# A change to a kernel

A Trainium2 kernel in raw Bass. Each change is traced through the code before it is run; then its result is given, and at the end why.

## The inputs

From the reference program:

~~~python
kernel_name = 'mk_conv_seq_d2_conv_nchw64_60dc70'
~~~

The reference program's inputs, by name, type and shape:

~~~text
x: float32 [2, 64, 512, 512]
L0_conv_conv_w: float32 [64, 64]
L0_conv_conv_b: float32 [64]
L0_conv_ln_w: float32 [64]
L0_conv_ln_b: float32 [64]
L1_conv_w1: float32 [64, 64, 20, 20]
~~~

## The kernel

This version passes the check below. Parts that the changes do not touch are left out, as marked.

~~~python
import numpy as np
import concourse.bass as bass
from concourse import mybir
from contextlib import ExitStack
N = 512
C = 64
NIMG = 2 * C
LOW = 259
MAIN = 256
REM = LOW - MAIN
TAPS = 8
CH = 4
BAND = 67
WIN = 96
RG = 16
NRG = NIMG // RG
MODES = 20
KC = 2 * MODES
UP = 66
RING = 16
PRE = 10
BIAS_ROW = 96
TINY = 1e-25
KEEP = 129
WIDE = 2 * KEEP
FREQ = MODES + 1
SB = 2 * FREQ
HALF = FREQ
FIRST = 16
OUTS = 4
SIZE = 46000
FIFTH = 80
GM = 8
# ... lines 34 to 37 left out
    lo = rec_lo
    hi = (rec_lo * np.array([-1.0, 1.0] * 4))[::-1]
# ... lines 40 to 93 left out
def stacked(v):
    bits = v.astype(np.float32).view(np.uint32)
    high = ((bits + 0x800) & np.uint32(0xFFFFF000)).view(np.float32).astype(np.float64)
    low = v - high
    gap = np.zeros((1, v.shape[1]))
    return np.concatenate([high, low[:HALF], gap, high, low[HALF:], gap])
def gauss():
    x = np.arange(-4, 5, dtype=np.float64)
    g = np.exp(-0.5 * x * x)
    return g / g.sum()
def up_start(m):
    return [0, 64, 129, LOW - UP][m]
def build(nc, x, conv_wt, conv_b, ln_w, ln_b, w_modes, k, out):
    fp32 = mybir.dt.float32
    ALU = mybir.AluOpType
    ACT = mybir.ActivationFunctionType
    AX = mybir.AxisListType
# ... lines 111 to 113 left out
    low_dram = nc.dram_tensor("low_scratch", (NIMG, LOW + 2, LOW), fp32).ap()
    f_dram = nc.dram_tensor("f_scratch", (N, KC, NIMG), fp32).ap()
    m_dram = nc.dram_tensor("m_scratch", (MODES, MODES, 2, C), fp32).ap()
    mb_dram = nc.dram_tensor("mb_scratch", (2, MODES, MODES, 2, C), fp32).ap()
    ctx = ExitStack()
    with ctx:
        sem = lambda name: ctx.enter_context(nc.semaphore(name))
        arena_t = ctx.enter_context(nc.sbuf_tensor("arena", [128, SIZE], fp32))
        upr = ctx.enter_context(nc.sbuf_tensor("upr", [128, CH, 128], f32r))
        rh = [ctx.enter_context(nc.sbuf_tensor(f"rh{i}", [128, CH, 2, 128], f32r)) for i in range(2)]
        rl = [ctx.enter_context(nc.sbuf_tensor(f"rl{i}", [128, CH, 2, 128], f32r)) for i in range(2)]
        hsyn = ctx.enter_context(nc.sbuf_tensor("hsyn", [128, N], f32r))
        wsyn = ctx.enter_context(nc.sbuf_tensor("wsyn", [128, WIDE], f32r))
        blk = [ctx.enter_context(nc.sbuf_tensor(f"blk{i}", [128, 2, 64], f32r)) for i in range(2)]
        ust = [ctx.enter_context(nc.sbuf_tensor(f"ust{i}", [128, N], f32r)) for i in range(2)]
        psum = ctx.enter_context(nc.psum_tensor("banks", [128, 8, 512], fp32))
        top = [0]
        def carve(*shape):
            n = int(np.prod(shape))
            v = arena_t[:, top[0]:top[0] + n]
            top[0] += n + n % 2
            assert top[0] <= SIZE, top[0]
            if len(shape) == 1:
                return v
            names = "abcd"[:len(shape)]
            return v.rearrange(f"p ({' '.join(names)}) -> p {' '.join(names)}",
                               **{c: s for c, s in zip(names[1:], shape[1:])})
        def spread(ap, dims):
            return bass.AP(tensor=ap.tensor, offset=ap.offset, ap=[ap.ap[0]] + [list(d) for d in dims])
        wmix = carve(128)
# ... lines 144 to 153 left out
        wt, lnw_bc, lnb_bc, cb_bc, sgn, rec_w, bias_c = (carve(C) for _ in range(7))
        bias_row = carve(C, 2)
        sums = carve(4)
        zero = carve(CH, N - WIDE)
        xs = [carve(CH, N) for _ in range(2)]
# ... lines 159 to 184 left out
        top[0] = keep_top
        w_ring = [carve(FIFTH, C) for _ in range(3)]
        top[0] = max(top[0], keep_top + CH * KC * 128)
        xm, xn, sp, sm = (carve(MODES, MODES) for _ in range(4))
        assert top[0] <= p2_top
        top[0] = p2_top
# ... lines 191 to 198 left out
        mneg = carve(8, C)
        top[0] = keep_top + 3 * FIFTH * C
        low_top = top[0]
        bb = carve(SB, NIMG)
        assert top[0] <= p2_top
        top[0] = keep_top + 2800
        hilo = carve(SB, NIMG)
        ot = [carve(CH, WIDE) for _ in range(OUTS)]
        assert top[0] <= low_top
# ... lines 208 to 211 left out
        const_in = sem("const_in")
        prep = sem("prep")
        zeroed = sem("zeroed")
        zero_out = sem("zero_out")
# ... lines 216 to 218 left out
        r_f = sem("r_f")
        r_sq = sem("r_sq")
        r_nd = sem("r_nd")
        r_rec = sem("r_rec")
        r_low = sem("r_low")
# ... lines 224 to 255 left out
        ft_in = [[sem(f"ft_in{i}_{j}") for j in range(2)] for i in range(CH)]
        spec = sem("spec")
        flip = sem("flip")
        pair_in = sem("pair_in")
        pm = sem("pm")
        w_in = [sem(f"w_in{i}") for i in range(5)]
        mode_done = sem("mode_done")
        diag_done = sem("diag_done")
        diag_out = [sem(f"diag_out{i}") for i in range(2)]
        syn_in = sem("syn_in")
        bb_zero = sem("bb_zero")
        mb_out = sem("mb_out")
        bb_in = sem("bb_in")
        split = sem("split")
        split_v = sem("split_v")
        tables = sem("tables")
        ust_done = sem("ust_done")
        mk_in = sem("mk_in")
        chan = sem("chan")
        blk_done = sem("blk_done")
        u_done = sem("u_done")
        u_copied = sem("u_copied")
        o_done = sem("o_done")
        ov_done = sem("ov_done")
        oa_done = sem("oa_done")
        o_out = [sem(f"o_out{i}") for i in range(OUTS)]
        NCONST = 9
        GROUPS = N // 2
        ITER = GROUPS // 4
        MIXES = GROUPS - 4
        def on(n, end=GROUPS):
            return not isinstance(n, int) or 0 <= n < end
        bank = lambda b: psum[:, b, :]
        block = ctx.enter_context(nc.Block())
        def upper(h):
            j = ((h * 2 + 1) * LOW + N) // (2 * N)
            return j % RING, (j + 1) % RING
        def rev(t, kind):
            if kind == 0:
                return bass.AP(tensor=t.tensor, offset=t.offset + MODES - 1, ap=[t.ap[0], [-1, MODES - 1]])
            if kind == 1:
                return bass.AP(tensor=t.tensor, offset=t.offset + MODES * (MODES - 1), ap=[t.ap[0], [-MODES, MODES - 1], [1, 1]])
            return bass.AP(tensor=t.tensor, offset=t.offset + MODES * MODES - 1, ap=[t.ap[0], [-MODES, MODES - 1], [-1, MODES - 1]])
        def load_pair(queue, s, src):
            for b in range(2):
                v = src.rearrange("p a b -> p (a b)")
                queue.dma_start(pair[b][64 * s:64 * s + 64, :], v[b:b + 127:2, :]).then_inc(pair_in, 16)
        def store_modes(queue, v, e):
            dst = m_dram.rearrange("a c b o -> (a c) b o")[FIFTH * v + e:FIFTH * v + FIFTH:GM, :, :].rearrange("g b o -> b g o")
            queue.dma_start(dst, diag[v % 2][2 * e:2 * e + 2, :, C * e:C * e + C]).then_inc(diag_out[v % 2], 16)
        def load_blocks(queue, parts):
            for even, odd in parts:
                for ga, gb, sh in ((0, 0, 0), (1, 1, 0), (1, 0, 1), (0, 1, 1)):
                    p, c = (odd if ga else even) + sh, FREQ * gb + sh
                    queue.dma_start(bb[p:p + MODES, c:c + MODES, :],
                                    mb_dram[min(ga + gb + sh, 1)].rearrange("a c b o -> c a (b o)")).then_inc(bb_in, 16)
        def load_const(queue, dst, src, done):
            n = src.shape[1]
            queue.dma_start(arena_t[0:src.shape[0], dst.offset:dst.offset + n], src).then_inc(done, 16)
        @block.sync
        def _(sp_):
            load_const(sp_, dwt_rem[0:6 * RG], k["dwt_rem"], dwt_in)
            for g in range(NRG):
                if g >= 2:
                    sp_.wait_ge(r_z, g - 1)
# ... lines 321 to 325 left out
            def image(n, s, wait):
                if wait is not None:
                    sp_.wait_ge(z_done, wait)
                sp_.dma_start(xs[s], x[bass.ds(n, 1), :, :].rearrange("a (m p) w -> p (a m) w", p=128)).then_inc(x_in[s], 16)
                sp_.dma_start(out[bass.ds(n, 1), :, KEEP:N - KEEP].rearrange("a (m p) w -> p (a m) w", p=128), zero)\
                   .then_inc(zero_out, 16)
# ... lines 332 to 336 left out
            for s in range(2):
                sp_.wait_ge(low_out[s], 16 * NIMG // 2)
                sp_.wait_ge(r_out[s], 3 * 16 * NRG // 2)
            sp_.wait_ge(zero_out, 16 * NIMG)
            sp_.dma_start(pre, low_dram[:, 0:PRE - 1, :]).then_inc(pre_in, 16)
            sp_.dma_start(xt[0], x[:, 0:4, :]).then_inc(xt_in[0], 16)
            sp_.dma_start(srow[0], low_dram[:, PRE - 1:PRE + 1, :]).then_inc(srow_in[0], 16)
            sp_.dma_start(xt[1], x[:, 4:8, :]).then_inc(xt_in[1], 16)
            sp_.dma_start(srow[1], low_dram[:, PRE + 1:PRE + 3, :]).then_inc(srow_in[1], 16)
            sp_.dma_start(arena_t[:, dft_h.offset:dft_h.offset + CH * 2 * MODES * WIN], k["dft_h"]).then_inc(tail_in, 16)
            def load_spectrum(m):
                for cs in range(2):
                    at = cs * MODES * 128
                    sp_.dma_start(ft[:, m, at:at + MODES * 128],
                                  f_dram[128 * m:128 * m + 128, cs * MODES:cs * MODES + MODES, :].rearrange("h k c -> h (k c)"))\
                       .then_inc(ft_in[m][cs], 16)
            def rows(i, last_window=False):
                for q in range(4):
                    n = i * 4 + q
                    s = q // 2
                    if last_window and q == 0:
                        sp_.wait_ge(y_done, GROUPS)
                        load_spectrum(0)
                    if last_window and q in (1, 2):
                        sp_.wait_ge(added, GROUPS)
                        load_spectrum(q)
                    if on(n - 5):
                        sp_.wait_ge(f_copied, n - 4)
                        sp_.dma_start(f_dram[bass.ds(n * 2 - 10, 2), :, :].rearrange("h k c -> k h c"), fs[1 - q % 2][0:KC, :, :])\
                           .then_inc(f_out[1 - q % 2], 16)
                    if q % 2 and on(n + 4):
                        sp_.wait_ge(y_done, n + 1)
                        sp_.dma_start(xt[s], x[:, bass.ds(i * 8 + (8 + 4 * s), 4), :]).then_inc(xt_in[s], 16)
                    if q % 2 and on(n + 4, MIXES):
                        sp_.wait_ge(mixed, n + (PRE + 1))
                        sp_.dma_start(srow[s], low_dram[:, bass.ds(i * 4 + (PRE + 3 + 2 * s), 2), :]).then_inc(srow_in[s], 16)
            rows(0)
            rows(1)
            with sp_.Fori(2, ITER - 2) as i:
                rows(i)
            rows(ITER - 2)
            rows(ITER - 1)
            rows(ITER, True)
            rows(ITER + 1)
            for s in range(2):
                sp_.wait_ge(f_out[s], 16 * GROUPS // 2)
            load_spectrum(CH - 1)
            for v in range(3):
                sp_.wait_ge(spec, v + 1)
                sp_.dma_start(w_ring[v], w_modes[:, FIFTH * v:FIFTH * v + FIFTH, :]).then_inc(w_in[v], 16)
            sp_.wait_ge(spec, CH)
            for dst, src in ((stage, k["syn_h"]), (stage_w, k["syn_w"])):
                sp_.dma_start(dst, src).then_inc(syn_in, 16)
            sp_.wait_ge(flip, 7)
            load_pair(sp_, 0, sp)
            for v in range(5):
                sp_.wait_ge(diag_done, 10 * (v + 1))
                if v < 2:
                    sp_.dma_start(w_ring[v], w_modes[:, FIFTH * (v + 3):FIFTH * (v + 4), :]).then_inc(w_in[v + 3], 16)
                for e in range(GM if v < 4 else GM // 2):
                    store_modes(sp_, v, e)
            sp_.wait_ge(diag_out[0], 16 * GM * 3)
            sp_.wait_ge(diag_out[1], 16 * GM * 2)
            sp_.dma_start(mk[0:100, :, :].rearrange("p a o -> p (a o)"),
                          m_dram.rearrange("a (c r) b o -> (a c) (r b o)", r=4)).then_inc(mk_in, 16)
            sp_.wait_ge(chan, 13)
            for sign, src in enumerate((mbl[0], mneg)):
                sp_.dma_start(mb_dram[sign:sign + 1].rearrange("s a (c r) b o -> (s a c) (r b o)", r=4),
                              src[0:100, :, :].rearrange("p a o -> p (a o)")).then_inc(mb_out, 16)
# ... lines 406 to 408 left out
            def store(n, s):
                sp_.wait_ge(ov_done, n + 1)
                sp_.wait_ge(oa_done, n + 1)
                dst = out[bass.ds(n, 1), :, :].rearrange("a (m p) w -> p (a m) w", p=128)
                for e in range(2):
                    sp_.dma_start(dst[:, :, e * (N - KEEP):e * (N - KEEP) + KEEP], ot[s][:, :, KEEP * e:KEEP * e + KEEP])\
                       .then_inc(o_out[s], 16)
# ... lines 416 to 421 left out
        def _(pool):
            pool.memset(zero, 0.0).then_inc(zeroed, 1)
            pool.memset(wmix, 0.0).then_inc(zeroed, 1)
            for s in range(2):
                pool.memset(rh[s][:, :, :, :].bitcast(fp32), 0.0).then_inc(zeroed, 1)
                pool.memset(rl[s][:, :, :, :].bitcast(fp32), 0.0).then_inc(zeroed, 1)
            pool.memset(eps, 1e-5).then_inc(zeroed, 1)
            for g in range(NRG):
                s = g % 2
                pool.wait_ge(r_rec, g + 1)
                if g >= 2:
                    pool.wait_ge(r_out[s], 48 * (g // 2))
                pool.tensor_tensor(low[s][0:48, 0, :], num[s][0:48, 0, :], rec[s][0:48, 0, :], ALU.mult).then_inc(r_low, 1)
            def product(n, s, reuse):
                pool.wait_ge(rec_done, n + 1)
                if reuse is not None:
                    pool.wait_ge(low_out[s], reuse)
                pool.tensor_tensor(low[s], num[s], rec[s], ALU.mult).then_inc(low_done, 1)
            for s in range(2):
                pool.wait_ge(r_out[s], 24 * NRG)
            product(0, 0, None)
            product(1, 1, None)
            with pool.Fori(1, NIMG // 2) as i:
                product(i * 2, 0, i * 16)
                product(i * 2 + 1, 1, i * 16)
            def window(i):
                for q in range(4):
                    n = i * 4 + q
                    if on(n - 2):
                        v = yp[(q - 2) % 4]
                        pool.wait_ge(rstd_done, n - 1)
                        wide = v.rearrange("p t (o b) -> p t o b", b=2)
                        pool.tensor_tensor(wide, wide, spread(rstd[q % 2], [(2, 8), (0, C), (1, 2)]), ALU.mult).then_inc(vn_done, 1)
                        pool.wait_ge(vn_done, n - 1)
                        pool.tensor_tensor(v, v, spread(lnq, [(0, 8), (1, 128)]), ALU.add).then_inc(vb_done, 1)
            window(0)
            window(1)
            with pool.Fori(2, ITER - 1) as i:
                window(i)
            window(ITER - 1)
            window(ITER)
            pool.wait_ge(pair_in, 64)
            pool.memset(bb, 0.0).then_inc(bb_zero, 1)
            for s in range(2):
                pool.memset(blk[s][:, :, 3 * HALF:].bitcast(fp32), 0.0).then_inc(bb_zero, 1)
            pool.wait_ge(split_v, 2)
            def block_of(n, s, first=False):
                if not first:
                    pool.wait_ge(u_done, n - 1)
                one = hilo[:, :, bass.ds(n, 1)]
                src = lambda dims: bass.AP(tensor=one.tensor, offset=one.offset, ap=[one.ap[0]] + dims)
                pool.tensor_copy(blk[s][:, :, 0:SB], src([[0, 2], [NIMG, SB]])).then_inc(blk_done, 1)
                pool.tensor_copy(blk[s][:, :, SB:3 * HALF], src([[NIMG * HALF, 2], [NIMG, HALF]])).then_inc(blk_done, 1)
            block_of(0, 0, True)
            block_of(1, 1, True)
            for n in range(2, FIRST):
                block_of(n, n % 2)
            pool.wait_ge(split_v, 4)
            with pool.Fori(FIRST // 2, NIMG // 2) as i:
                block_of(i * 2, 0)
                block_of(i * 2 + 1, 1)
        @block.scalar
        def _(act):
            for half in range(2):
                act.dma_start(wt[64 * half:64 * half + 64, :], conv_wt).then_inc(const_in, 16)
            for dst, src in ((lnw_bc, ln_w), (lnb_bc, ln_b), (cb_bc, conv_b)):
                act.dma_start(dst, bass.AP(tensor=src.tensor, offset=0, ap=[[0, 128], [1, C]])).then_inc(const_in, 16)
            act.dma_start(acol, bass.AP(tensor=ln_w.tensor, offset=0, ap=[[1, C], [0, 2], [1, 1]])).then_inc(const_in, 16)
            for dst, name in ((up_w, "up_w"), (up_h, "up_h"), (dft_w, "dft_w")):
                load_const(act, dst, k[name], const_in)
            for g in range(NRG + 2):
                if g < NRG:
                    s = g % 2
                    act.wait_ge(r_z, g + 1)
                    if g >= 2:
                        act.wait_ge(r_f, g - 1)
                    act.activation(zrem[s].rearrange("p m f n -> p (m f n)"), psum[:, s, 0:CH * 96], ACT.Copy).then_inc(r_zc, 1)
                if 1 <= g <= NRG:
                    n = g - 1
                    s = n % 2
                    act.wait_ge(r_f, n + 1)
                    if n >= 2:
                        act.wait_ge(r_nd, 2 * (n - 1))
                    act.activation(hl[s][0:48, 0, :], psum[0:48, 6 + s, 0:LOW], ACT.Copy).then_inc(r_sq, 1)
                    act.activation(sqa[s][0:48, 0, :], psum[0:48, 4 + s, 0:LOW], ACT.Square, scale=10.0).then_inc(r_sq, 1)
                    act.activation(sqb[s][0:48, 0, :], psum[0:48, 6 + s, 0:LOW], ACT.Square, scale=10.0).then_inc(r_sq, 1)
                if g >= 2:
                    n = g - 2
                    s = n % 2
                    act.wait_ge(r_low, n + 1)
                    dst = low_dram[RG * n:RG * n + RG, :, :]
                    act.dma_start(dst[:, MAIN:LOW, :], low[s][0:48, 0, :]).then_inc(r_out[s], 16)
                    for extra in range(2):
                        act.dma_start(dst[:, LOW + extra:LOW + extra + 1, :], low[s][2:48:REM, 0:1, :]).then_inc(r_out[s], 16)
            act.wait_ge(r_nd, 2 * NRG)
            def copy_z(n, s, first=False):
                for m in range(CH):
                    act.wait_ge(z_done, n * 4 + (m + 1))
                    if not first and m == 0:
                        act.wait_ge(lhhl_done, n - 1)
                    act.activation(zs[s][:, m, :], bank(m), ACT.Copy).then_inc(z_copied, 1)
            def squares(n, s, first=False):
                act.wait_ge(lhhl_done, n + 1)
                if not first:
                    act.wait_ge(nd_done, n * 2 - 2)
                act.activation(hl[s], psum[:, 6:8, 0:LOW], ACT.Copy).then_inc(sq_done, 1)
                act.activation(sqa[s], psum[:, 4:6, 0:LOW], ACT.Square, scale=10.0).then_inc(sq_done, 1)
                act.activation(sqb[s], psum[:, 6:8, 0:LOW], ACT.Square, scale=10.0).then_inc(sq_done, 1)
            def store_low(n, s):
                act.wait_ge(low_done, n + 1)
                act.dma_start(low_dram[bass.ds(n, 1), 0:MAIN, :].rearrange("a (t p) w -> p (a t) w", p=128), low[s])\
                   .then_inc(low_out[s], 16)
            copy_z(0, 0, True)
            copy_z(1, 1, True)
            squares(0, 0, True)
            copy_z(2, 0)
            squares(1, 1, True)
            store_low(0, 0)
            with act.Fori(1, NIMG // 2 - 1) as i:
                copy_z(i * 2 + 1, 1)
                squares(i * 2, 0)
                store_low(i * 2 - 1, 1)
                copy_z(i * 2 + 2, 0)
                squares(i * 2 + 1, 1)
                store_low(i * 2, 0)
            copy_z(NIMG - 1, 1)
            squares(NIMG - 2, 0)
# ... lines 549 to 555 left out
            act.activation(upr[:, :, :], up_w, ACT.Copy).then_inc(rhi, 1)
            act.wait_ge(prep, 17)
            def high(row, pair_n, s, half, b):
                act.wait_ge(mixed, row + 1)
                if on(pair_n - 2):
                    act.wait_ge(upped, pair_n - 1)
                act.activation(rh[s][0:UP, :, half, :], psum[0:UP, b, :].rearrange("p (m c) -> p m c", c=128), ACT.Copy)\
                    .then_inc(rhi, 1)
            def ring_pair(pair_n, reuse=None):
                act.wait_ge(upped, pair_n + 1)
                if reuse is not None:
                    act.wait_ge(added, reuse)
                both = psum[:, 5:7, :].rearrange("p k (m r c) -> p (k m) r c", r=2, c=128)
                for r in range(2):
                    slot = (pair_n * 2 + r) % RING
                    act.activation(ring[:, bass.ds(slot, 1), :].rearrange("p a (m c) -> p (a m) c", c=128), both[:, :, r, :], ACT.Copy)\
                        .then_inc(ringed, 1)
# ... lines 573 to 578 left out
            def window(i):
                for q in range(4):
# ... lines 581 to 590 left out
                    if on(n - 2):
                        act.wait_ge(summed, n - 1)
                        if on(n - 4):
                            act.wait_ge(rstd_done, n - 3)
                        act.activation(std[s], var[s], ACT.Sqrt, bias=eps, scale=1.0 / C).then_inc(std_done, 1)
                    if on(n - 1):
                        act.wait_ge(added, n)
                        if on(n - 3):
                            act.wait_ge(summed, n - 2)
                        act.activation(sq[1 - s], yp[(q - 1) % 4], ACT.Square).then_inc(squared, 1)
                    if q == 2 and on(n, MIXES):
                        ring_pair(i * 2 + PRE // 2, reuse)
                    if q == 0 and on(n - 4, MIXES):
                        ring_pair(i * 2 + PRE // 2 - 1, reuse)
                    if on(n - 3):
# ... lines 606 to 616 left out
            window(ITER + 1)
            act.wait_ge(flip, 7)
            load_pair(act, 1, sm)
            for g in range(50):
                act.wait_ge(mode_done, g + 1)
                v = g // 10
                if v >= 2 and g % 10 == 0:
                    act.wait_ge(diag_out[v % 2], 16 * GM * (v // 2))
                act.activation(diag[v % 2][0:16, g % 10, :], psum[0:16, g % 4, :], ACT.Copy).then_inc(diag_done, 1)
# ... lines 626 to 634 left out
            act.wait_ge(bb_in, 16 * 12)
            for lo, hi in ((0, FIRST), (FIRST, NIMG)):
                act.activation(hilo[:, SB // 2:, lo:hi].bitcast(f32r), bb[:, SB // 2:, lo:hi], ACT.Copy).then_inc(split, 1)
            def high_of(n, s):
                act.wait_ge(u_done, n + 1)
                if not (isinstance(n, int) and n < 2):
                    act.wait_ge(o_done, n * 2 - 2)
                act.activation(ust[s][:, :], psum[:, s, :], ACT.Copy).then_inc(u_copied, 1)
            def lower(n, s, round_):
                act.wait_ge(o_done, n * 2 + 2)
                if round_ is not None:
                    act.wait_ge(o_out[s], round_ * 32)
                act.activation(ot[s][:, 2:4, :], psum[:, 4:6, 0:WIDE], ACT.Copy).then_inc(oa_done, 1)
# ... lines 648 to 661 left out
        def _(dve):
            dve.wait_ge(const_in, 16 * NCONST)
            dve.wait_ge(zeroed, 7)
            dve.tensor_scalar(sgn, lnw_bc, 0.0, 2.0, ALU.is_ge, ALU.mult).then_inc(prep, 1)
            dve.scalar_tensor_tensor(rec_w, lnw_bc, -1.0, lnw_bc, ALU.mult, ALU.max).then_inc(prep, 1)
            dve.scalar_tensor_tensor(acol, acol, -1.0, acol, ALU.mult, ALU.max).then_inc(prep, 1)
            dve.tensor_reduce(sums[:, 0:1], wt, axis=AX.X, op=ALU.add).then_inc(prep, 1)
            dve.tensor_reduce(sums[:, 1:2], cb_bc, axis=AX.X, op=ALU.add).then_inc(prep, 1)
            dve.wait_ge(prep, 5)
            dve.tensor_scalar(sgn, sgn, -1.0, None, ALU.add).then_inc(prep, 1)
            dve.tensor_scalar(rec_w, rec_w, TINY, None, ALU.max).then_inc(prep, 1)
            dve.tensor_scalar(acol, acol, TINY, None, ALU.max).then_inc(prep, 1)
            dve.tensor_scalar(sums[:, 2:4], sums[:, 0:2], -1.0 / C, None, ALU.mult).then_inc(prep, 1)
            dve.wait_ge(prep, 9)
            dve.reciprocal(rec_w, rec_w).then_inc(prep, 1)
            dve.wait_ge(prep, 10)
            lnq2 = lnq.rearrange("p (o b) -> p o b", b=2)
            wm2 = wmix.rearrange("p (o b) -> p o b", b=2)
            for b in range(2):
                h = slice(64 * b, 64 * b + 64)
                dve.tensor_tensor(lnq2[:, :, b], lnb_bc, rec_w, ALU.mult)
                dve.scalar_tensor_tensor(bias_row[:, :, b], cb_bc, sums[:, 3:4], sgn, ALU.add, ALU.mult)
                dve.scalar_tensor_tensor(wm2[h, :, b], wt[h, :], sums[h, 2:3], sgn[h, :], ALU.add, ALU.mult).then_inc(prep, 1)
            dve.wait_ge(prep, 12)
            bias = spread(bias_row[BIAS_ROW:BIAS_ROW + 1, :, :], [(0, 8), (1, 128)])
            for s in range(2):
                flat8 = lambda t: t[BIAS_ROW:BIAS_ROW + 1, :, :, :].rearrange("p m r c -> p (m r) c")
                dve.tensor_copy(flat8(rh[s]), bias).then_inc(prep, 1)
                dve.wait_ge(prep, 13 + 2 * s)
                dve.tensor_tensor(flat8(rl[s]), bias, flat8(rh[s]).bitcast(fp32), ALU.subtract).then_inc(prep, 1)
            dve.tensor_copy(sums[:, 0:1], sums[:, 2:3]).then_inc(prep, 1)
            def gate(n, s, lh, hl_v, sa, sb, nu, de, re, squares, nd, done, count, reuse):
                dve.wait_ge(squares, n * 3 + 3)
                if reuse is not None:
                    dve.wait_ge(reuse[0], reuse[1])
                dve.tensor_tensor(nu, lh, hl_v, ALU.add).then_inc(nd, 1)
                dve.scalar_tensor_tensor(de, sa, 1.0 + 1e-6, sb, ALU.add, ALU.add).then_inc(nd, 1)
                dve.wait_ge(nd, n * 2 + 2)
                dve.reciprocal(re, de).then_inc(done, 1)
            for g in range(NRG):
                s = g % 2
                c = lambda t: t[s][0:48, 0, :]
                gate(g, s, psum[0:48, 4 + s, 0:LOW], c(hl), c(sqa), c(sqb), c(num), c(den), c(rec),
                     r_sq, r_nd, r_rec, g, (r_low, g - 1) if g >= 2 else None)
            dve.wait_ge(r_low, NRG)
            def image(n, s, reuse=True):
                gate(n, s, psum[:, 4:6, 0:LOW], hl[s], sqa[s], sqb[s], num[s], den[s], rec[s],
                     sq_done, nd_done, rec_done, n, (low_done, n - 1) if reuse else None)
            image(0, 0, False)
            image(1, 1, False)
            with dve.Fori(1, NIMG // 2) as i:
                image(i * 2, 0)
                image(i * 2 + 1, 1)
            for s in range(2):
                dve.wait_ge(low_out[s], 16 * NIMG // 2)
            def low_part(row, s, half, b):
                dve.wait_ge(rhi, row + 2)
                dve.tensor_tensor(rl[s][0:UP, :, half, :], psum[0:UP, b, :].rearrange("p (m c) -> p m c", c=128),
                                  rh[s][0:UP, :, half, :].bitcast(fp32), ALU.subtract).then_inc(rlo, 1)
            for r in range(PRE):
                low_part(r, r // 2 % 2, r % 2, r % 4)
            def invert(n, s):
                if on(n - 2, GROUPS):
                    dve.wait_ge(std_done, n - 1)
                    if on(n - 4):
                        dve.wait_ge(vn_done, n - 3)
                    dve.reciprocal(rstd[s], std[s]).then_inc(rstd_done, 1)
            def add_row(q, h, hh, slot, f, base):
                o = yp[q].rearrange("p (m h) c -> p m h c", h=2)[:, :, hh, :]
                return dve.scalar_tensor_tensor(
                    o, ring[:, bass.ds(slot, 1), :].rearrange("p a (m c) -> p (a m) c", c=128),
                    up_h[:, bass.ds(h, 1), f:f + 1].rearrange("p a b -> p (a b)"), o if base is None else base[:, :, hh, :],
                    ALU.mult, ALU.add)
# ... lines 735 to 769 left out
            window(ITER)
            dve.wait_ge(spec, CH)
            flat = xm.rearrange("p a b -> p (a b)")
            dve.tensor_scalar(flat, psum[:, 0, 0:400], acol, None, ALU.mult).then_inc(flip, 1)
            dve.wait_ge(flip, 1)
            dve.tensor_copy(xn[:, 0, 0:1], xm[:, 0, 0:1]).then_inc(flip, 1)
            dve.tensor_copy(xn[:, 0, 1:], rev(xm, 0)).then_inc(flip, 1)
            dve.tensor_copy(xn[:, 1:, 0:1], rev(xm, 1)).then_inc(flip, 1)
            dve.tensor_copy(xn[:, 1:, 1:], rev(xm, 2)).then_inc(flip, 1)
            dve.wait_ge(flip, 5)
            dve.tensor_tensor(sp, xm, xn, ALU.add).then_inc(flip, 1)
            dve.tensor_tensor(sm, xm, xn, ALU.subtract).then_inc(flip, 1)
            dve.wait_ge(pair_in, 64)
            for b in range(2):
# ... lines 784 to 788 left out
            dve.tensor_copy(mpad[0:100, :, 4:4 + C], mk[0:100]).then_inc(chan, 1)
            dve.tensor_copy(mpad[0:100, :, 0:4], spread(mk[0:100, :, 0:1], [(C, 8), (0, 4)])).then_inc(chan, 1)
            dve.tensor_copy(mpad[0:100, :, 4 + C:8 + C], spread(mk[0:100, :, C - 1:C], [(C, 8), (0, 4)])).then_inc(chan, 1)
            dve.wait_ge(chan, 3)
            dve.tensor_scalar(mbl[0][0:100], mpad[0:100, :, 0:C], g9[0], None, ALU.mult).then_inc(chan, 1)
            for t in range(1, 9):
                dve.wait_ge(chan, 3 + t)
                dve.scalar_tensor_tensor(mbl[t % 2][0:100], mpad[0:100, :, t:t + C], g9[t], mbl[1 - t % 2][0:100], ALU.mult, ALU.add)\
                   .then_inc(chan, 1)
            dve.wait_ge(chan, 12)
            dve.tensor_scalar(mneg[0:100], mbl[0][0:100], -1.0, None, ALU.mult).then_inc(chan, 1)
            dve.wait_ge(bb_in, 16 * 12)
            lows = slice(64, 64 + SB)
            for t, (lo, hi) in enumerate(((0, FIRST), (FIRST, NIMG))):
                dve.tensor_copy(hilo[:, 0:SB // 2, lo:hi].bitcast(f32r), bb[:, 0:SB // 2, lo:hi]).then_inc(split_v, 1)
                dve.wait_ge(split, t + 1)
                dve.wait_ge(split_v, 2 * t + 1)
                dve.tensor_tensor(hilo[lows, :, lo:hi], bb[lows, :, lo:hi], hilo[lows, :, lo:hi], ALU.subtract).then_inc(split_v, 1)
            def low_of(n, s):
                dve.wait_ge(u_copied, n + 1)
                dve.tensor_tensor(ust[s][lows, :], psum[lows, s, :], ust[s][lows, :].bitcast(fp32), ALU.subtract)\
                   .then_inc(ust_done, 1)
            def upper_half(n, s, round_):
                dve.wait_ge(o_done, n * 2 + 1)
                if round_ is not None:
                    dve.wait_ge(o_out[s], round_ * 32)
                dve.tensor_copy(ot[s][:, 0:2, :], psum[:, 2:4, 0:WIDE]).then_inc(ov_done, 1)
            low_of(0, 0)
            low_of(1, 1)
            for q in range(OUTS):
# ... lines 819 to 829 left out
        def _(pe):
            pe.wait_ge(dwt_in, 16 * 3)
            for g in range(NRG + 1):
                if g < NRG:
                    s = g % 2
                    pe.wait_ge(r_in[s], 16 * (g // 2 + 1))
# ... lines 836 to 841 left out
                if g >= 1:
                    n = g - 1
                    s = n % 2
                    pe.wait_ge(r_zc, n + 1)
                    if n >= 2:
                        pe.wait_ge(r_nd, 2 * (n - 1))
                        pe.wait_ge(r_sq, 3 * (n - 1))
                    for f in range(2):
                        for m in range(CH):
                            ws = min(64 * m, LOW - WIN)
                            last = pe.matmul(psum[0:48, 4 + 2 * f + s, ws:ws + WIN], zrem[s][:, m, 1 - f, :],
                                             dwt_w[:, m, f, :], start=(m == 0), stop=(m == CH - 1), skip_group_check=True)
                    last.then_inc(r_f, 1)
            pe.wait_ge(r_zc, NRG)
            pe.wait_ge(r_sq, 3 * NRG)
            pe.wait_ge(r_nd, 2 * NRG)
            def along_h(n, s, xcount, first=False):
                pe.wait_ge(x_in[s], xcount)
                for c in range(CH):
                    if not first:
                        pe.wait_ge(z_copied, n * 4 + (c - 3))
                    o = psum[:, c, :].rearrange("p (f n) -> p f n", f=2)
                    for m in range(CH):
                        w = min(BAND, MAIN - 64 * m)
                        last = pe.matmul(o[:, :, 64 * m:64 * m + w], xs[s][:, m, 128 * c:128 * c + 128],
                                         dwt_h[:, m, :, 0:w], start=(m == 0), stop=(m == CH - 1), skip_group_check=True)
                    last.then_inc(z_done, 1)
            def along_w(n, s, first=False):
                pe.wait_ge(z_copied, n * 4 + 4)
                if not first:
                    pe.wait_ge(sq_done, n * 3)
                    pe.wait_ge(nd_done, n * 2 - 1)
                for f in range(2):
                    for t in range(2):
                        for m in range(CH):
                            ws = min(64 * m, LOW - WIN)
                            at = MAIN * (1 - f) + 128 * t
                            last = pe.matmul(psum[:, 4 + 2 * f + t, ws:ws + WIN], zs[s][:, m, at:at + 128],
                                             dwt_w[:, m, f, :], start=(m == 0), stop=(m == CH - 1), skip_group_check=True)
                last.then_inc(lhhl_done, 1)
            along_h(0, 0, 16, True)
            along_h(1, 1, 16)
            along_w(0, 0, True)
            along_h(2, 0, 32)
            along_w(1, 1)
            with pe.Fori(1, NIMG // 2 - 1) as i:
                along_h(i * 2 + 1, 1, i * 16 + 16)
                along_w(i * 2, 0)
                along_h(i * 2 + 2, 0, i * 16 + 32)
                along_w(i * 2 + 1, 1)
            along_h(NIMG - 1, 1, NIMG * 8)
            along_w(NIMG - 2, 0)
            along_w(NIMG - 1, 1)
            pe.wait_ge(sq_done, 3 * NIMG)
            pe.wait_ge(nd_done, 2 * NIMG)
            pe.wait_ge(prep, 17)
            def mix(tile, row, b):
                for m in range(CH):
                    last = pe.matmul(psum[0:UP, b, 128 * m:128 * m + 128], tile[:, row, up_start(m):up_start(m) + UP],
                                     wmix, start=True, stop=True)
                last.then_inc(mixed, 1)
            def upsample(p, s):
                pe.wait_ge(rlo, p * 2 + 2)
                if on(p - 1):
                    pe.wait_ge(ringed, p * 2)
                for m in range(CH):
                    for t in (rh, rl):
                        last = pe.matmul(psum[:, 5 + m // 2, 256 * (m % 2):256 * (m % 2) + 256], upr[:, m, :],
                                         t[s][:, m, :, :].rearrange("p r c -> p (r c)"), start=(t is rh), stop=(t is rl))
                last.then_inc(upped, 1)
            pe.wait_ge(pre_in, 16)
# ... lines 913 to 921 left out
            def w_spectrum(n, s):
                pe.wait_ge(t_done, n + 1)
                if on(n - 1):
                    pe.wait_ge(f_copied, n)
                for m in range(CH):
                    last = pe.matmul(psum[0:KC, 7, 0:256], dft_w[:, m, :],
                                     tt[s][:, m, :, :].rearrange("p h c -> p (h c)"), start=(m == 0), stop=(m == CH - 1))
                last.then_inc(f_done, 1)
            def window(i):
                for q in range(4):
                    n = i * 4 + q
                    s = q % 2
                    if on(n, MIXES):
# ... lines 935 to 937 left out
                        mix(srow[q // 2], q % 2, 4)
                    if q == 2 and on(n, MIXES):
                        upsample(i * 2 + PRE // 2, 1)
                    if q == 0 and on(n - 4, MIXES):
                        upsample(i * 2 + PRE // 2 - 1, 0)
                    if on(n):
# ... lines 944 to 960 left out
            def along_h_part(m, cs):
                pe.wait_ge(ft_in[m][cs], 16)
                for k2 in range(MODES):
                    at = (cs * MODES + k2) * 128
                    last = pe.matmul(psum[:, 0, MODES * k2:MODES * k2 + WIN], ft[:, m, at:at + 128], dft_h[:, m, cs, k2, :],
                                     start=(m == 0 and k2 == 0 and cs == 0), stop=(m == 3 and k2 == MODES - 1 and cs == 1),
                                     skip_group_check=True)
                if cs:
                    last.then_inc(spec, 1)
            for q in range(4):
                w_spectrum(GROUPS + q - 4, q % 2)
# ... lines 972 to 976 left out
            for part in range(3, 2 * CH):
                along_h_part(part // 2, part % 2)
            pe.wait_ge(flip, 1)
            pe.wait_ge(pm, 4)
            for g in range(50):
                v = g // 10
                if g % 10 == 0:
                    pe.wait_ge(w_in[v], 16)
                if g >= 4:
                    pe.wait_ge(diag_done, g - 3)
                at = GM * (g % 10)
                pe.matmul(psum[0:16, g % 4, :], pmix[:, GM * g:GM * g + GM, :].rearrange("p m b -> p (m b)"),
                          w_ring[v % 3][:, at:at + GM, :].rearrange("p m o -> p (m o)"), start=True, stop=True).then_inc(mode_done, 1)
            def along_h_of(n, s):
                pe.wait_ge(blk_done, n * 2 + 2)
                if not (isinstance(n, int) and n < 2):
                    pe.wait_ge(ust_done, n - 1)
                pe.matmul(psum[:, s, :], blk[s][:, :, :].rearrange("p j k -> p (j k)"), hsyn[:, :], start=True, stop=True)\
                  .then_inc(u_done, 1)
            def along_w_of(n, s):
                pe.wait_ge(ust_done, n + 1)
                for half in range(2):
                    if not (isinstance(n, int) and n < 1):
                        pe.wait_ge(oa_done if half else ov_done, n)
                    for t in range(2):
                        c = 2 * half + t
                        last = pe.matmul(psum[:, 2 + c, 0:WIDE], ust[s][:, 128 * c:128 * c + 128], wsyn[:, :], start=True, stop=True)
                    last.then_inc(o_done, 1)
# ... lines 1005 to 1015 left out
def kernel(**inputs):
# ... lines 1017 to 1021 left out
    wn = w1[:, :, neg][:, :, :, neg]
    w_modes = np.concatenate([w1, wn]).transpose(0, 3, 2, 1).reshape(2 * C, MODES * MODES, C)
    arrays = {
        "x": inputs["x"].reshape(NIMG, N, N), "conv_wt": inputs["L0_conv_conv_w"].T, "conv_b": inputs["L0_conv_conv_b"],
        "ln_w": inputs["L0_conv_ln_w"], "ln_b": inputs["L0_conv_ln_b"], "w_modes": w_modes,
    }
    arrays = {n: np.ascontiguousarray(a) for n, a in arrays.items()}
    consts = constants()
    handle = lambda n, a: nc.dram_tensor(n, a.shape, mybir.dt.float32, kind="ExternalInput").ap()
    aps = {n: handle(n, a) for n, a in arrays.items()}
    k = {n: handle("k_" + n, a) for n, a in consts.items()}
    out = nc.dram_tensor("out", (NIMG, N, N), mybir.dt.float32, kind="ExternalOutput").ap()
# ... lines 1034 to 1038 left out
~~~

## The check

Each version is built for the chip and then run in the instruction-level simulator with its race detector on. The run must end, and the outputs must be finite and agree with the reference within bounds. A version can fail by a data race, a semaphore race, a deadlock, NaN or inf, wrong values, a read of memory that it has not written, or a refusal by the build. The simulator fills memory that was never written with NaN and refuses most reads of bytes that still belong to an earlier tile.

## Change 1, to the kernel above

~~~diff
--- before.py
+++ after.py
@@ -268,6 +268,7 @@
         bb_in = sem("bb_in")
         split = sem("split")
         split_v = sem("split_v")
+        split_p = sem("split_p")
         tables = sem("tables")
         ust_done = sem("ust_done")
         mk_in = sem("mk_in")
@@ -296,6 +297,7 @@
             if kind == 1:
                 return bass.AP(tensor=t.tensor, offset=t.offset + MODES * (MODES - 1), ap=[t.ap[0], [-MODES, MODES - 1], [1, 1]])
             return bass.AP(tensor=t.tensor, offset=t.offset + MODES * MODES - 1, ap=[t.ap[0], [-MODES, MODES - 1], [-1, MODES - 1]])
+        lows = slice(64, 64 + SB)
         def load_pair(queue, s, src):
             for b in range(2):
                 v = src.rearrange("p a b -> p (a b)")
@@ -350,6 +352,9 @@
                     sp_.dma_start(ft[:, m, at:at + MODES * 128],
                                   f_dram[128 * m:128 * m + 128, cs * MODES:cs * MODES + MODES, :].rearrange("h k c -> h (k c)"))\
                        .then_inc(ft_in[m][cs], 16)
+            def load_fifth(v):
+                sp_.wait_ge(spec, v + 1)
+                sp_.dma_start(w_ring[v], w_modes[:, FIFTH * v:FIFTH * v + FIFTH, :]).then_inc(w_in[v], 16)
             def rows(i, last_window=False):
                 for q in range(4):
                     n = i * 4 + q
@@ -360,6 +365,8 @@
                     if last_window and q in (1, 2):
                         sp_.wait_ge(added, GROUPS)
                         load_spectrum(q)
+                    if last_window and q == 3:
+                        load_fifth(0)
                     if on(n - 5):
                         sp_.wait_ge(f_copied, n - 4)
                         sp_.dma_start(f_dram[bass.ds(n * 2 - 10, 2), :, :].rearrange("h k c -> k h c"), fs[1 - q % 2][0:KC, :, :])\
@@ -381,14 +388,13 @@
             for s in range(2):
                 sp_.wait_ge(f_out[s], 16 * GROUPS // 2)
             load_spectrum(CH - 1)
-            for v in range(3):
-                sp_.wait_ge(spec, v + 1)
-                sp_.dma_start(w_ring[v], w_modes[:, FIFTH * v:FIFTH * v + FIFTH, :]).then_inc(w_in[v], 16)
+            load_fifth(1)
             sp_.wait_ge(spec, CH)
+            sp_.wait_ge(flip, 7)
+            load_pair(sp_, 0, sp)
+            load_fifth(2)
             for dst, src in ((stage, k["syn_h"]), (stage_w, k["syn_w"])):
                 sp_.dma_start(dst, src).then_inc(syn_in, 16)
-            sp_.wait_ge(flip, 7)
-            load_pair(sp_, 0, sp)
             for v in range(5):
                 sp_.wait_ge(diag_done, 10 * (v + 1))
                 if v < 2:
@@ -474,9 +480,15 @@
                 pool.tensor_copy(blk[s][:, :, SB:3 * HALF], src([[NIMG * HALF, 2], [NIMG, HALF]])).then_inc(blk_done, 1)
             block_of(0, 0, True)
             block_of(1, 1, True)
-            for n in range(2, FIRST):
+            for n in range(2, FIRST // 2):
                 block_of(n, n % 2)
-            pool.wait_ge(split_v, 4)
+            pool.wait_ge(split, 2)
+            pool.wait_ge(split_v, 3)
+            pool.wait_ge(blk_done, FIRST)
+            pool.tensor_tensor(hilo[lows, :, FIRST:], bb[lows, :, FIRST:], hilo[lows, :, FIRST:], ALU.subtract).then_inc(split_p, 1)
+            pool.wait_ge(split_p, 1)
+            for n in range(FIRST // 2, FIRST):
+                block_of(n, n % 2)
             with pool.Fori(FIRST // 2, NIMG // 2) as i:
                 block_of(i * 2, 0)
                 block_of(i * 2 + 1, 1)
@@ -513,7 +525,6 @@
                     act.dma_start(dst[:, MAIN:LOW, :], low[s][0:48, 0, :]).then_inc(r_out[s], 16)
                     for extra in range(2):
                         act.dma_start(dst[:, LOW + extra:LOW + extra + 1, :], low[s][2:48:REM, 0:1, :]).then_inc(r_out[s], 16)
-            act.wait_ge(r_nd, 2 * NRG)
             def copy_z(n, s, first=False):
                 for m in range(CH):
                     act.wait_ge(z_done, n * 4 + (m + 1))
@@ -533,6 +544,7 @@
                    .then_inc(low_out[s], 16)
             copy_z(0, 0, True)
             copy_z(1, 1, True)
+            act.wait_ge(r_nd, 2 * NRG)
             squares(0, 0, True)
             copy_z(2, 0)
             squares(1, 1, True)
@@ -682,14 +694,6 @@
                 dve.tensor_tensor(lnq2[:, :, b], lnb_bc, rec_w, ALU.mult)
                 dve.scalar_tensor_tensor(bias_row[:, :, b], cb_bc, sums[:, 3:4], sgn, ALU.add, ALU.mult)
                 dve.scalar_tensor_tensor(wm2[h, :, b], wt[h, :], sums[h, 2:3], sgn[h, :], ALU.add, ALU.mult).then_inc(prep, 1)
-            dve.wait_ge(prep, 12)
-            bias = spread(bias_row[BIAS_ROW:BIAS_ROW + 1, :, :], [(0, 8), (1, 128)])
-            for s in range(2):
-                flat8 = lambda t: t[BIAS_ROW:BIAS_ROW + 1, :, :, :].rearrange("p m r c -> p (m r) c")
-                dve.tensor_copy(flat8(rh[s]), bias).then_inc(prep, 1)
-                dve.wait_ge(prep, 13 + 2 * s)
-                dve.tensor_tensor(flat8(rl[s]), bias, flat8(rh[s]).bitcast(fp32), ALU.subtract).then_inc(prep, 1)
-            dve.tensor_copy(sums[:, 0:1], sums[:, 2:3]).then_inc(prep, 1)
             def gate(n, s, lh, hl_v, sa, sb, nu, de, re, squares, nd, done, count, reuse):
                 dve.wait_ge(squares, n * 3 + 3)
                 if reuse is not None:
@@ -703,6 +707,14 @@
                 c = lambda t: t[s][0:48, 0, :]
                 gate(g, s, psum[0:48, 4 + s, 0:LOW], c(hl), c(sqa), c(sqb), c(num), c(den), c(rec),
                      r_sq, r_nd, r_rec, g, (r_low, g - 1) if g >= 2 else None)
+            dve.wait_ge(prep, 12)
+            bias = spread(bias_row[BIAS_ROW:BIAS_ROW + 1, :, :], [(0, 8), (1, 128)])
+            for s in range(2):
+                flat8 = lambda t: t[BIAS_ROW:BIAS_ROW + 1, :, :, :].rearrange("p m r c -> p (m r) c")
+                dve.tensor_copy(flat8(rh[s]), bias).then_inc(prep, 1)
+                dve.wait_ge(prep, 13 + 2 * s)
+                dve.tensor_tensor(flat8(rl[s]), bias, flat8(rh[s]).bitcast(fp32), ALU.subtract).then_inc(prep, 1)
+            dve.tensor_copy(sums[:, 0:1], sums[:, 2:3]).then_inc(prep, 1)
             dve.wait_ge(r_low, NRG)
             def image(n, s, reuse=True):
                 gate(n, s, psum[:, 4:6, 0:LOW], hl[s], sqa[s], sqb[s], num[s], den[s], rec[s],
@@ -798,12 +810,11 @@
             dve.wait_ge(chan, 12)
             dve.tensor_scalar(mneg[0:100], mbl[0][0:100], -1.0, None, ALU.mult).then_inc(chan, 1)
             dve.wait_ge(bb_in, 16 * 12)
-            lows = slice(64, 64 + SB)
-            for t, (lo, hi) in enumerate(((0, FIRST), (FIRST, NIMG))):
-                dve.tensor_copy(hilo[:, 0:SB // 2, lo:hi].bitcast(f32r), bb[:, 0:SB // 2, lo:hi]).then_inc(split_v, 1)
-                dve.wait_ge(split, t + 1)
-                dve.wait_ge(split_v, 2 * t + 1)
-                dve.tensor_tensor(hilo[lows, :, lo:hi], bb[lows, :, lo:hi], hilo[lows, :, lo:hi], ALU.subtract).then_inc(split_v, 1)
+            dve.tensor_copy(hilo[:, 0:SB // 2, :FIRST].bitcast(f32r), bb[:, 0:SB // 2, :FIRST]).then_inc(split_v, 1)
+            dve.wait_ge(split, 1)
+            dve.wait_ge(split_v, 1)
+            dve.tensor_tensor(hilo[lows, :, :FIRST], bb[lows, :, :FIRST], hilo[lows, :, :FIRST], ALU.subtract).then_inc(split_v, 1)
+            dve.tensor_copy(hilo[:, 0:SB // 2, FIRST:].bitcast(f32r), bb[:, 0:SB // 2, FIRST:]).then_inc(split_v, 1)
             def low_of(n, s):
                 dve.wait_ge(u_copied, n + 1)
                 dve.tensor_tensor(ust[s][lows, :], psum[lows, s, :], ust[s][lows, :].bitcast(fp32), ALU.subtract)\
@@ -853,8 +864,6 @@
                                              dwt_w[:, m, f, :], start=(m == 0), stop=(m == CH - 1), skip_group_check=True)
                     last.then_inc(r_f, 1)
             pe.wait_ge(r_zc, NRG)
-            pe.wait_ge(r_sq, 3 * NRG)
-            pe.wait_ge(r_nd, 2 * NRG)
             def along_h(n, s, xcount, first=False):
                 pe.wait_ge(x_in[s], xcount)
                 for c in range(CH):
@@ -881,6 +890,8 @@
                 last.then_inc(lhhl_done, 1)
             along_h(0, 0, 16, True)
             along_h(1, 1, 16)
+            pe.wait_ge(r_sq, 3 * NRG)
+            pe.wait_ge(r_nd, 2 * NRG)
             along_w(0, 0, True)
             along_h(2, 0, 32)
             along_w(1, 1)
~~~

### Trace

1. Hunks, in order.
 - New semaphore `split_p`. `lows` (partitions 64 to 105) is hoisted to build level.
 - Sync: `load_fifth(v)` is added, with `load_fifth(0)` inside `rows(ITER, True)` at q=3, `load_fifth(1)` after `load_spectrum(CH - 1)`, and `load_fifth(2)` after the pair loads. The `stage` loads now follow the flip wait. Touches `w_ring`, `spec`, `w_in`, `flip`, `syn_in`.
 - Pool: blocks 0 to 7, then waits, a subtract on `hilo[lows, :, FIRST:]`, then blocks 8 to 15.
 - ACT: the `r_nd` wait moves after two `copy_z` calls.
 - DVE: the bias block on `rh`, `rl`, `sums`, `prep` moves after the gate loop. The second-half subtract leaves DVE.
 - PE: the `r_sq`/`r_nd` waits move after two `along_h` calls. Banks 0-3 against 4-7.

2. Can `load_fifth(0)` hang Sync? It waits `spec` >= 1, raised by `along_h_part(0, 1)`. In `rows(ITER, True)` n = GROUPS+q, so q=0,1,2 store f groups GROUPS-5, -4, -3. At q=3 the block stands before the store of GROUPS-2, and GROUPS-1 follows in `rows(ITER + 1)`. PE's last `w_spectrum(GROUPS - 1)` needs `f_copied` = GROUPS-1, that is, group GROUPS-2 copied into `fs[0]`, whose previous user GROUPS-4 was stored at q=1. Copying GROUPS-1 into `fs[1]` needs GROUPS-3, stored at q=2. None of these needs a store behind the block.

3. Where is part 1 issued? The lines inside that PE loop are left out, but `for part in range(3, 2 * CH)` leaves parts 0, 1 and 2 to them. Their inputs `ft_in[0][0]`, `ft_in[0][1]`, `ft_in[1][0]` are loaded at q=0 and q=1, before the wait. Even if all four `w_spectrum` calls came first, step 2 lets them finish.

4. Does `w_ring[0]` overwrite live bytes? It takes FIFTH*C = 80*64 = 5120 floats from `keep_top`. One m of `ft` is KC*128 = 40*128 = 5120 floats, and `keep_top + CH * KC * 128` indicates that `ft` starts at the same place; its carve line is left out. Then `w_ring[v]` lies on `ft[:, v]`, and `spec` >= v+1 says both halves of that m were read. The earlier tenants were already displaced by `load_spectrum(0)` behind `y_done`. The formerly preceding `f_out` waits guarded `f_dram` for `load_spectrum(3)`, and they still precede it. `fs` is not under `ft[:, 0]` if that load was legal.

5. `load_fifth(1)` needs `spec` 2: part 3 uses `ft_in[1][1]`, issued at q=1. `load_fifth(2)` comes after `spec` CH. PE waits `w_in[2]` at g=20, and Sync issues it before its first `diag_done` wait. `load_pair` needs flip 7, which DVE reaches from `spec` CH alone. No cycle.

6. The delayed `stage` loads: could something Sync needs next be waiting on `syn_in`? The consumer is left out. Up to `load_fifth(2)` Sync needs only `spec` and `flip`, and DVE's printed flip sequence has no `syn_in` wait; ACT waits flip 7 and issues its pair loads with none either. The stage bytes were already written with only `syn_in` reporting completion; starting later adds no earlier overlap.

7. ACT: may `copy_z(0)` and `copy_z(1)` run before the moved `r_nd` wait? At g = NRG+1 ACT already waited `r_low` >= NRG. Pool raises that after `r_rec` NRG, and DVE raises that after `wait_ge(nd, n * 2 + 2)`, which is 2*NRG at the end. So `r_nd` was complete anyway, and PE's `zrem` reads were covered by `r_f` NRG.

8. PE: `along_h(0)` and `along_h(1)` write banks 0-3. The remainder phase has ACT reading banks 0 and 1 (`psum[:, s, ...]`), closed by `r_zc` NRG. ACT and DVE remainder reads are in banks 4-7, so the banks differ, and the skill page on PSUM says different banks run clean. `along_w(0)`, first writer of 4-7, is behind both moved waits. `along_h(1)` at c=0 needs `z_copied` 1, supplied by `copy_z(0)`, which ACT reaches without needing anything further from PE. Sync's reload of `xs[0]` may now come sooner, but behind `z_done` 4, when its readers are done.

9. DVE bias block: `prep` runs 5, 9, 10, 12, then 13 to 16 and 17. The visible readers wait 17, after the low phase. `rh`/`rl` are their own tensors, zeroed before `zeroed` 7. `bias_row` and `sums` now live through the gate loop; they are carved before `xs`, and the remainder carves come among the left-out lines further on, with no printed reset in between. ACT's and PE's `prep` waits do not feed the gates, so no cycle.

10. Split counts. `split_v`: 1 copy of :FIRST, 2 subtract of :FIRST, 3 copy of FIRST:. Pool's first wait of 2 can only be met once the subtract, an earlier instruction of the in-order DVE stream, is complete. Its later wait of 3 plus `split` 2 covers both writers of `hilo[:, :, FIRST:]`: DVE rows 0-20 and ACT rows 21-41. No printed wait for `split_v` 4 remains.

11. Blocks 0 to 7 give 8*2 = 16 increments, so `blk_done` >= FIRST = 16 is met by Pool itself. Can block 7 be reached? It waits `u_done` 6. PE's block 5 needs `ust_done` 4, thus ACT `high_of` and DVE `low_of`; both engines issue them after their split work, neither waiting on `split_p`. On the output side, `ot` is drained by stores. No cycle.

12. Pool's subtract is legal: operands are all SBUF, start partition 64, 42 partitions, fp32. In place, equal addresses. The GPSIMD page warns that cores are not ordered between Pool instructions; `wait_ge(split_p, 1)` stands before blocks 8-15 and the loop. The first block reading columns >= 16 is n = 16, at i = 8. Blocks 8-15 read columns 8-15, made by DVE and ACT and covered by `split_v` 2, since DVE waits `split` 1 before its subtract.

13. Pool now reads `bb` while synthesis runs. Is `bb` overwritten? `bb` sits at keep_top+15360 to 20736. `hilo` is 2800 to 8176 and `ot` adds 4*1032 = 4128, ending at 12304. `blk` and `ust` are separate. Columns below 16 of `hilo`, read by earlier blocks, are disjoint from those written.

14. Forecast: every followed suspicion closes. The riskiest access is the early `w_ring[0]` load, closed by `sp_.wait_ge(spec, v + 1)`; next is Pool's subtract, closed by `split` 2, `split_v` 3 and `split_p` 1. What remains is in left-out carves and PE lines. The version should pass.

Verdict before the run: it passes the check (chance of passing: 88 in 100).

### Result

The version passed the check.

## Why change 1 passed

A near version failed with a data race:

~~~text
RaceCondition: Serialization hazard (Pool instruction with Q7 core 4 reading SBUF partitions 64-79 then Pool instruction with Q7 core 0 reading SBUF partitions 64-79): the earlier instruction is Pool instruction #679 and engine Pool is only synchronized with Pool instructions through #675 when the current instruction issues; two Q7 cores both reading, or both writing, the same 16 SBUF partitions at the same time can corrupt data and hang the Pool engine (seen on trn2 hardware). Make the Pool engine wait for the earlier instruction's completion before it issues the current one.
Earlier instruction:
[cut]
~~~

From that version to this one:

~~~diff
--- before.py
+++ after.py
@@ -485,8 +485,9 @@
             pool.wait_ge(split, 2)
             pool.wait_ge(split_v, 3)
+            pool.wait_ge(blk_done, FIRST)
             pool.tensor_tensor(hilo[lows, :, FIRST:], bb[lows, :, FIRST:], hilo[lows, :, FIRST:], ALU.subtract).then_inc(split_p, 1)
+            pool.wait_ge(split_p, 1)
             for n in range(FIRST // 2, FIRST):
                 block_of(n, n % 2)
-            pool.wait_ge(split_p, 1)
             with pool.Fori(FIRST // 2, NIMG // 2) as i:
                 block_of(i * 2, 0)
~~~

The fragile place is the added Pool subtract. `lows` starts at partition 64, so its Q7 core 0 reads partitions 64-79. The `block_of` copies start at partition 0, where core 4 serves 64-79. The rule comes from the message: two Q7 cores must not both read, or both write, the same 16 partitions at once; disjoint columns do not help.

In block 7, `pool.wait_ge(u_done, n - 1)` waits for 6. That proves blocks 0 to 5 finished and leaves the copies of blocks 6 and 7 open. `split` and `split_v` count ACT and DVE work only. `pool.wait_ge(blk_done, FIRST)` needs 8*2 = 16, every earlier copy.

The near version lacks that wait. Its message has core 4 first, then core 0, with Pool synchronized through #675 and the earlier instruction #679. This fits a copy before the subtract, likely the last one of block 7; the message's detail is cut.

The reverse pair, subtract then block 8, is kept apart by `pool.wait_ge(split_p, 1)`, moved ahead of blocks 8-15. In the near version it stood after them; that pair's failure is not run alone.

On a chip. No chip run of this version is shown, and a pass in the simulator leaves that open.

The trace in hindsight. The pass was foreseen, but step 11 treated the `blk_done` wait only as a count that can be reached, never as what separates cores 4 and 0. Step 12 decided the rest: it applied the page's core-order warning to `split_p`, yet called the subtract legal without counting cores from its start partition 64. Step 13's disjoint columns do not answer this hazard. The pass settles the doubts on `spec`, `syn_in` and the moved `r_nd` and `prep` waits, for the simulator only. Steps 3, 4, 6 and 9 leaned on left-out lines.

To carry over. When a Pool compute instruction is added whose operand starts at another partition than its Pool neighbours, map the Q7 cores from each start, and check for a completion wait both before and after it wherever different cores touch the same 16 partitions, even on disjoint columns.
